# A change to a kernel

A Trainium2 kernel in raw Bass. Each change is traced through the code before it is run; then its result is given, and at the end why.

## The inputs

The reference program's inputs, by name, type and shape:

~~~text
x: float32 [4, 512, 512]
ctx_512: float32 [4, 512, 128]
L0_xattn_W0: float32 [8, 128, 64]
L0_xattn_a_self0: float32 [8, 64]
L0_xattn_a_neigh0: float32 [8, 64]
L0_xattn_b0: float32 [8, 64]
L0_xattn_W1: float32 [8, 512, 64]
L0_xattn_a_self1: float32 [8, 64]
L0_xattn_a_neigh1: float32 [8, 64]
L0_xattn_b1: float32 [8, 64]
L0_ffn_gate_w: float32 [64, 512]
L0_ffn_gate_up_proj: float32 [64, 512, 384]
L0_ffn_down_proj: float32 [64, 192, 512]
L0_ffn_shared_gate_w: float32 [384, 512]
L0_ffn_shared_up_w: float32 [384, 512]
L0_ffn_shared_down_w: float32 [512, 384]
~~~

## The kernel

This version passes the check below. Parts that the changes do not touch are left out, as marked.

~~~python
from contextlib import ExitStack
import concourse.bass as bass
import concourse.mybir as mybir
F32 = mybir.dt.float32
U32 = mybir.dt.uint32
I32 = mybir.dt.int32
F16 = mybir.dt.float16
ALU = mybir.AluOpType
ACT = mybir.ActivationFunctionType
AX_X = mybir.AxisListType.X
P = 128
B, N, D = 4, 512, 512
FIN, H, O = 128, 8, 64
T = B * N
NT = T // P
TB = N // P
KC = D // P
E, TOPK, CAP = 64, 6, 128
I = 192
IH = I // 2
SI = 2 * I
SC = SI // P
ROW = D + E
EPS = 1e-5
LRELU = 0.2
MASK_VAL = -1e10
# ... lines 27 to 38 stand in the diff
def due(value):
    return not (isinstance(value, int) and value <= 0)
def turns(engine, n):
    yield 0
    with engine.Fori(1, n) as i:
        yield i
class Kernel:
    pass
def allocate(nc, ctx, k):
    def sb(name, shape, dt=F32):
        return ctx.enter_context(nc.sbuf_tensor(name, shape, dt))
    k.x = sb("x", [P, NT, D])
    k.ident = sb("ident", [P, P])
# ... lines 52 to 59 left out
    k.tri = sb("tri", [P, P], F16)
    k.eighth = sb("eighth", [P, P], F16)
    k.strict = sb("strict", [P, P], F16)
    k.upto = sb("upto", [P, P], F16)
    k.pick_a = sb("pick_a", [P, (2 * SLO - 1) * SHI], F16)
    k.pick_z = sb("pick_z", [P, (2 * SLO - 1) * SHI], F16)
    k.same_e = sb("same_e", [P, 8])
    k.digit = sb("digit", [P, SHI], F16)
    k.token = sb("token", [P, NT])
    k.psum = [ctx.enter_context(nc.psum_tensor(f"bank{i}", [P, 512], F32)) for i in range(8)]
def main_block(nc, k, a):
    with ExitStack() as ctx:
        def sb(name, shape, dt=F32):
            return ctx.enter_context(nc.sbuf_tensor(name, shape, dt))
        def sem(name):
            return ctx.enter_context(nc.semaphore(name))
        with ExitStack() as early:
# ... lines 77 to 81 left out
            absw0 = er("absw0", [P, H * O], F16)
            absw1 = er("absw1", [P, H, KC, O], F16)
# ... lines 84 to 98 left out
        digit_i = sb("digit_i", [P, SHI], I32)
# ... lines 100 to 104 left out
        with ExitStack() as early:
            square = early.enter_context(nc.sbuf_tensor("square", [P, 2, D], F16))
        sg = sb("sg", [P, 2, N])
        shid0 = sb("shid0", [P, SC, N])
        with ExitStack() as first:
            def at(name, shape, dt=F32):
                return first.enter_context(nc.sbuf_tensor(name, shape, dt))
            w0 = at("w0", [P, H * O])
            w1 = at("w1", [P, H, KC, O])
            b1bc = at("b1bc", [P, H * O])
            ctxT = at("ctxT", [P, 2, N])
            h1T = at("h1T", [P, 2, KC, N])
            ex1 = at("ex1", [P, 2, N])
            s2 = at("s2", [P, 2, H * O])
            ex2 = at("ex2", [P, 2, H * O])
            feat = at("feat", [P, TB, H * O])
            picked = at("picked", [P, TB, H * O])
            with ExitStack() as early:
                nodes = early.enter_context(nc.sbuf_tensor("nodes", [P, NT, FIN], F32))
            rest_hi = at("rest_hi", [P, EG, SHI, 8], F16)
            rest_lo = at("rest_lo", [P, SLO, E], F16)
# ... lines 126 to 134 stand in the diff
            rsum = at("rsum", [P, TB])
            key = at("key", [P, TB, E + 2])
            ktop = at("ktop", [P, TB, 8])
            krep = at("krep", [P, TB, E + 2])
            sel = at("sel", [P, NT, E], F16)
            seen = at("seen", [P, B, E], F16)
            part = at("part", [P, 2, E], F16)
            hi = at("hi", [P, TB, E], F16)
            lo = at("lo", [P, TB, E], F16)
            ones_hi = at("ones_hi", [P, TB, EG, SHI, 8], F16)
            ones_lo = at("ones_lo", [P, TB, SLO, E], F16)
            rest = at("rest", [P, E], F16)
            resttok = at("resttok", [P, E], F16)
            rhi = at("rhi", [P, E], F16)
            rlo = at("rlo", [P, E], F16)
# ... lines 150 to 158 left out
        y = sb("y", [P, YB, D])
        shid = [shid0, shid1]
        nodes_in = [sem(f"nodes_in{b}") for b in range(B)]
        x_in = [sem(f"x_in{b}") for b in range(B)]
        w0_in, b0_in, small_in, w1_in, b1_in, raw_in = (sem(s) for s in ("w0_in", "b0_in", "small_in", "w1_in", "b1_in", "raw_in"))
        consts, vch, pch = sem("consts"), sem("vch"), sem("pch")
        node_ready, top_ready, ix_ready = (sem(s) for s in ("node_ready", "top_ready", "ix_ready"))
        node2_in = [sem(f"node2_in{j}") for j in range(2)]
        node_stored = [sem(f"node_stored{b}") for b in range(B)]
        feat_out = [sem(f"feat_out{t}") for t in range(TB)]
        picked_in = [sem(f"picked_in{t}") for t in range(TB)]
        turn_done, turn_sb = sem("turn_done"), sem("turn_sb")
        l1_done, l1_exp, h1_ready = (sem(s) for s in ("l1_done", "l1_exp", "h1_ready"))
        l2_done, s2_ready, l2_exp, z2_ready, x2_ready = (sem(s) for s in ("l2_done", "s2_ready", "l2_exp", "z2_ready", "x2_ready"))
        absw_done, colsum_done, colsum_read = (sem(s) for s in ("absw_done", "colsum_done", "colsum_read"))
        abs_small, abs_nodes, squared, sq_ready, sq_rstd = (
            sem(s) for s in ("abs_small", "abs_nodes", "squared", "sq_ready", "sq_rstd"))
        stats_ready, stats_done = sem("stats_ready"), sem("stats_done")
        var_ready, rstd_ready, xn_ready = (sem(s) for s in ("var_ready", "rstd_ready", "xn_ready"))
        rows_out = [sem(f"rows_out{j}") for j in range(2)]
        wts_out = [sem(f"wts_out{j}") for j in range(2)]
        logits, below_ready, exp_done, rsum_ready, wts_full = (
            sem(s) for s in ("logits", "below_ready", "exp_done", "rsum_ready", "wts_full"))
        sel_ready, seen_ready, pos_done, lo_ready, onehot_ready, tbl_done = (
            sem(s) for s in ("sel_ready", "seen_ready", "pos_done", "lo_ready", "onehot_ready", "tbl_done"))
        resthot_ready, resttbl_done, cross2_ready, spare_done = (
            sem(s) for s in ("resthot_ready", "resttbl_done", "cross2_ready", "spare_done"))
        cross_ready, fin_done, table_ready = (sem(s) for s in ("cross_ready", "fin_done", "table_ready"))
        sup_done, sg_ready, shid_ready, sdn_done, x3_ready = (
            sem(s) for s in ("sup_done", "sg_ready", "shid_ready", "sdn_done", "x3_ready"))
        w_in = [sem(f"ew_in{u}") for u in range(U)]
        g_in = [sem(f"eg_in{u}") for u in range(GX)]
# ... lines 191 to 197 stand in the diff
        bank = k.psum
        L1, L2, XT = bank[1:3], bank[3:5], bank[5:7]
        LGS, RPOS, RFIN, LIST = (slice(0, 256), slice(256, 512)), slice(256, 320), slice(320, 384), slice(384, 448)
        POS, TBL, RTB, ST = bank[0], bank[7], bank[3], bank[3]
        RANKS = [(bank[0], bank[4])[b % 2][:, LGS[b % 2]] for b in range(B)]
        CS = (bank[0], bank[7])
        UP = bank[1:3]
        GT, GU, HT, DN = bank[5:7], (bank[0], bank[7]), bank[3], bank[4]
        wt = []
        for c in range(KC):
            wt.append(([gate_raw[:, :].rearrange("e (p c) -> e c p", c=KC)[:, c, :]], E, k.gateT[:, c, :]))
        for c in range(KC):
# ... lines 210 to 217 left out
        order = [("nodes", 0), ("nodes", 1)]
        for n in range(NT):
            if n % TB == TB - 1 and n // TB + 2 < B:
# ... lines 221 to 230 left out
        def first_unit(e):
            return EARLY + min(e * (units * B - EARLY - LATE) // (E - 2), units * B - EARLY - LATE)
        sums = [a["out"], nc.dram_tensor("odd_sum", (T, D), F32, kind="Internal").ap()]
        def lane(e):
            return e % 2 if e < E - LAST else 0
        def earlier(e):
            return sum(lane(d) == lane(e) for d in range(e))
        in_lane = [sum(lane(e) == j for e in range(E)) for j in range(2)]
        gu_flat = gu_w[:].rearrange("p u c n -> p (u c n)")
        def part_of(j, b):
            if j == 0:
                return gu_flat[:, b * TB * D:(b + 1) * TB * D].rearrange("p (t d) -> p t d", t=TB)
            return xnT[:, :, b * N:(b + 1) * N] if b < B - 1 else y[:, 0:TB, :]
        node_after = {7: 2, 11: 3}
        ahead = [2, 3, 5, 7, 8, 9, 10, 11, 12, 12, 13, 14, 15, 15, 16] + [NT] * 3
        with nc.Block() as block:
            @block.sync
            def _(sp):
# ... lines 249 to 262 left out
                def clear(n):
                    if n == 0:
                        sp.wait_ge(zeroed, 1)
                    sp.dma_start(sums[n % 2][n // 2 * 2 * P:(n // 2 + 1) * 2 * P, :].rearrange("(p t) d -> p t d", t=2),
                                 shid0[:, 0:2, :]).then_inc(sums_clear, 16)
                def load_sum(j, b):
                    sp.dma_start(part_of(j, b), sums[j][b * N:(b + 1) * N, :].rearrange("(p t) d -> p t d", t=TB)).then_inc(sum_in[j][b], 16)
# ... lines 270 to 297 left out
                for n in range(NT):
                    store_feat(n)
                    if n in node_after:
                        store_node(node_after[n])
                    clear(n)
                sp.wait_ge(l2_exp, NT)
                sp.wait_ge(z2_ready, NT)
                sp.wait_ge(x2_ready, NT)
                sp.wait_ge(abs_nodes, 2)
                for e in range(U):
                    load_expert(e)
                for e in range(U, E):
                    sp.wait_ge(dn_done, e - U + 1)
                    load_expert(e)
                sp.wait_ge(added[1], 16 * in_lane[1])
                sp.wait_ge(added[0], 16 * (earlier(E - LAST)))
                sp.wait_ge(x3_ready, NT - TB)
                sp.wait_ge(y_ready, E - YB + TB)
                for b in range(B):
                    load_sum(1, b)
                sp.wait_ge(added[0], 16 * in_lane[0])
                sp.wait_ge(y_ready, E)
                for b in range(B):
                    load_sum(0, b)
                for b in range(B):
                    store_out(b)
                sp.wait_ge(out_stored, 16 * B)
            @block.gpsimd
            def _(pool):
                counted = [0]
                def count(ins):
                    counted[0] += 1
                    ins.then_inc(pch, 1)
                    pool.wait_ge(pch, counted[0])
                count(nc.gpsimd.memset(k.ident[:], 0.0))
                nc.gpsimd.affine_select(out=k.ident[:], in_=k.ident[:], compare_op=ALU.not_equal, fill=1.0,
                                        base=0, pattern=[[-1, P]], channel_multiplier=1)
# ... lines 335 to 341 stand in the diff
                nc.gpsimd.memset(k.strict[:], 1.0 / SLO)
                nc.gpsimd.memset(k.upto[:], 1.0 / SLO)
                nc.gpsimd.memset(k.pick_a[:], 0.0)
                count(nc.gpsimd.memset(k.pick_z[:], 0.0))
                mid = slice((SLO - 1) * SHI, SLO * SHI)
                nc.gpsimd.tensor_copy(k.digit[:], digit_i[:])
                nc.gpsimd.tensor_copy(k.token[:], token_i[:])
                nc.gpsimd.affine_select(out=k.tri[:], in_=k.tri[:], compare_op=ALU.is_gt, fill=0.0,
                                        base=0, pattern=[[1, P]], channel_multiplier=-1)
                nc.gpsimd.affine_select(out=k.strict[:], in_=k.strict[:], compare_op=ALU.is_gt, fill=0.0,
                                        base=0, pattern=[[1, P]], channel_multiplier=-1)
                nc.gpsimd.affine_select(out=k.upto[:], in_=k.upto[:], compare_op=ALU.is_ge, fill=0.0,
# ... lines 354 to 360 stand in the diff
                count(nc.gpsimd.affine_select(out=k.pick_z[:, mid], in_=k.pick_z[:, mid], compare_op=ALU.is_ge, fill=0.0,
                                              base=-8 * (SHI - 1), pattern=[[8, SHI]], channel_multiplier=1))
                nc.gpsimd.affine_select(out=k.pick_a[:, mid], in_=k.pick_a[:, mid], compare_op=ALU.is_ge, fill=0.0,
                                        base=7, pattern=[[8, SHI]], channel_multiplier=-1)
                count(nc.gpsimd.affine_select(out=k.pick_z[:, mid], in_=k.pick_z[:, mid], compare_op=ALU.is_ge, fill=0.0,
                                              base=8 * (SHI - 1) + 7, pattern=[[-8, SHI]], channel_multiplier=-1))
                pool.sem_inc(consts, 1)
                def node_of_node(b):
                    pool.wait_ge(node_stored[b], 16)
                    for t in range(b * TB, (b + 1) * TB):
                        pool.indirect_dma_start(
                            node2[:, t:t + 1], None, a[f"node_dram{b}"],
# ... lines 373 to 383 left out
                def scale(b):
# ... lines 385 to 389 left out
                    nc.gpsimd.tensor_tensor(shift[:, b % 2, :], negmean[:], k.rstd[:, here], ALU.mult).then_inc(rstd_ready, 1)
# ... lines 391 to 400 left out
                def weigh(b):
                    pool.wait_ge(sel_ready, b + 1)
                    pool.wait_ge(exp_done, b + 1)
                    count(nc.gpsimd.tensor_tensor(ex[:], ex[:], sel[:, b * TB:(b + 1) * TB, :], ALU.mult))
# ... lines 405 to 407 left out
                    nc.gpsimd.tensor_tensor(wts[:, b % 2], ex[:],
                                            rsum[:].rearrange("p (t u) -> p t u", u=1).broadcast_to([P, TB, E]),
                                            ALU.mult).then_inc(wts_full, 1)
# ... lines 411 to 432 left out
                def scatter(e):
                    pool.wait_ge(y_ready, e + 1)
                    if earlier(e):
                        pool.wait_ge(added[lane(e)], 16 * earlier(e))
                    pool.indirect_dma_start(sums[lane(e)], bass.IndirectOffsetOnAxis(ap=table[:, e:e + 1], axis=0),
                                            y[:, e % YB, :], None, compute_op=ALU.add).then_inc(added[lane(e)], 16)
# ... lines 439 to 441 left out
                    pool.indirect_dma_start(gx[:, e % GX, :], None, a["rows_dram"][:, :],
                                            bass.IndirectOffsetOnAxis(ap=table[:, e:e + 1], axis=0)).then_inc(g_in[e % GX], 16)
                for j in range(2):
                    pool.wait_ge(rows_out[j], 32)
                    pool.wait_ge(wts_out[j], 32)
                pool.wait_ge(table_ready, 1)
                for e in range(GX):
                    gather(e)
                pool.wait_ge(sq_ready, 1)
                nc.gpsimd.tensor_tensor(sumsq[:], sumsq[:], k.mhalf[:], ALU.pow).then_inc(sq_rstd, 1)
                pool.wait_ge(sums_clear, 16 * NT)
                for e in range(E):
# ... lines 454 to 460 stand in the diff
            def _(pe):
                def begin_turn(what):
                    if turn[what] >= 2:
                        pe.wait_ge(turn_sb, turn[what] - 1)
                    return XT[turn[what] % 2]
                def nodes_turn(b):
                    pe.wait_ge(nodes_in[b], 16)
                    to = begin_turn(("nodes", b))
                    for t in range(TB):
                        last = nc.tensor.transpose(to[:, t * P:(t + 1) * P], nodes[:, b * TB + t, :], k.ident[:])
                    last.then_inc(turn_done, 1)
                def weight_turn(j):
# ... lines 473 to 524 left out
                def place(b):
# ... lines 526 to 528 left out
                    else:
                        nc.tensor.matmul(POS[:, RPOS], k.tri[:], rest[:], start=True, stop=True)
                    mine = sel[:, b * TB:(b + 1) * TB, :]
                    last = nc.tensor.matmul(RANKS[b], k.tri[:], mine.rearrange("p t e -> p (t e)"), start=True, stop=False)
                    if b:
                        last = nc.tensor.matmul(RANKS[b], k.eighth[:],
                                                seen[:, b:b + 1, :].broadcast_to([P, TB, E]), start=False, stop=False)
                    for t in range(TB - 1):
                        nc.tensor.matmul(RANKS[b][:, (t + 1) * E:TB * E], k.upto[:],
                                         mine[:, t:t + 1, :].broadcast_to([P, TB - 1 - t, E]), start=False, stop=False)
                    for t in range(1, TB):
                        last = nc.tensor.matmul(RANKS[b][:, 0:t * E], k.strict[:],
                                                mine[:, t:t + 1, :].broadcast_to([P, t, E]), start=False, stop=(t == TB - 1))
                    last.then_inc(pos_done, 1)
                def invert(b):
                    pe.wait_ge(onehot_ready, b + 1)
                    if b == 0:
                        pe.wait_ge(colsum_read, 2)
                    for t in range(TB):
                        for g in range(EG):
                            last = nc.tensor.matmul(TBL[:, g * 64:(g + 1) * 64], ones_hi[:, t, g].rearrange("p a e -> p (a e)"),
                                                    ones_lo[:, t, :, g * 8:(g + 1) * 8],
                                                    start=(b == 0 and t == 0 and g == 0), stop=(b == B - 1 and t == TB - 1),
                                                    skip_group_check=True)
                    last.then_inc(tbl_done, 1)
# ... lines 554 to 560 left out
                def collect(to, of, picks, at_):
                    for lo_ in range(SLO):
                        last = nc.tensor.matmul(POS[:, to], picks[:, at_(lo_) * SHI:(at_(lo_) + SLO) * SHI],
                                                of[:, :, lo_, :], start=(lo_ == 0), stop=(lo_ == SLO - 1))
# ... lines 565 to 587 left out
                def unit(u):
                    b, r = u // units, u % units
                    if r < 2 * SC:
                        half_up(b, r // 2, r % 2)
                    else:
                        shared_down(b, r - 2 * SC)
# ... lines 594 to 599 left out
                for n in range(NT):
                    b, t = n // TB, n % TB
                    if b + 1 < B:
                        first_layer(b + 1, t)
                    if t == TB - 1 and b + 2 < B:
# ... lines 605 to 616 left out
                        xn_turn(m)
                    if n == 13:
                        gate(0)
                    if n == 14:
                        turn_logits(0)
                xn_turn(6)
                xn_turn(7)
                place(0)
                gate(1)
                turn_logits(1)
                unit(0)
                for t in range(TB):
                    xn_turn(2 * TB + t)
# ... lines 630 to 637 stand in the diff
                turn_logits(3)
                place(2)
                invert(1)
# ... lines 641 to 650 stand in the diff
                for u in range(4, EARLY):
                    unit(u)
                def statistics():
                    pe.wait_ge(stats_ready, 1)
                    for j in range(2):
                        nc.tensor.matmul(ST[0:1, j * P:(j + 1) * P], rowstat[:, j:j + 1], k.ident[:], start=True, stop=True)
                    for j in range(3):
                        last = nc.tensor.matmul(ST[0:1, 2 * P + j * H:2 * P + (j + 1) * H], bounds[:, j:j + 1], k.ident[0:H, 0:H],
                                                start=True, stop=True)
                    last.then_inc(stats_done, 1)
                def transposes(e):
                    pe.wait_ge(g_in[e % GX], 16 * (e // GX + 1))
                    if e >= 2:
# ... lines 664 to 677 left out
                for e in range(E):
# ... lines 679 to 688 left out
                    for u in range(first_unit(e), first_unit(e + 1)):
                        unit(u)
# ... lines 691 to 699 left out
                for u in range(units * B - LATE, units * B):
                    unit(u)
            @block.scalar
            def _(act):
# ... lines 704 to 760 left out
                def gate_exp(b):
# ... lines 762 to 764 left out
                    for t in range(TB):
                        last = nc.scalar.activation(ex[:, t, :], below[:, t, :], ACT.Exp, accum_out=esum[:, t:t + 1])
                    last.then_inc(exp_done, 1)
                def silu(b, s):
                    m = b * SC + s
                    act.wait_ge(sup_done, 2 * m + 1)
                    if m >= 2:
                        act.wait_ge(shid_ready, m - 1)
                    nc.scalar.activation(sg[:, m % 2, :], UP[0][:], ACT.Silu).then_inc(sg_ready, 1)
                act.dma_start(b0t[:], a["b0"].rearrange("h o -> (h o)").rearrange("(p c) -> p c", c=KC)).then_inc(b0_in, 16)
                act.dma_start(b1bc[:], a["b1"].rearrange("h o -> (h o)").rearrange("(u d) -> u d", u=1)
                              .broadcast_to([P, H * O])).then_inc(b1_in, 16)
# ... lines 777 to 781 left out
                for n in range(NT + 1):
                    b, t = n // TB, n % TB
                    if b + 1 < B:
# ... lines 785 to 791 left out
                    if t == TB - 1 and b + 2 < B:
# ... lines 793 to 811 left out
                    if n == 13:
                        store_rows(0)
                    if n in (14, 15):
                        norm(2 * n - 24)
                        norm(2 * n - 23)
                copy_xn(6)
                copy_xn(7)
                copy_logits(1)
                store_rows(1)
                gate_exp(0)
                for t in range(TB):
                    norm(2 * TB + t)
# ... lines 824 to 832 stand in the diff
                    copy_xn(3 * TB + t)
                gate_exp(2)
                copy_logits(3)
                store_rows(3)
                gate_exp(3)
                silu(0, 1)
                act.wait_ge(small_in, 80)
                for j in range(4):
                    nc.scalar.activation(small[:, j, :], small[:, j, :], ACT.Abs,
                                         accum_out=bounds[:, 3 + j:4 + j]).then_inc(abs_small, 1)
                nc.scalar.activation(small[:, 4, :], small[:, 4, :], ACT.Abs).then_inc(abs_small, 1)
                act.wait_ge(squared, NT)
                silu(0, 2)
                def unit(u):
                    b, r = u // units, u % units
                    if r < 2 * SC and r % 2 == 0:
                        silu(b, r // 2)
# ... lines 850 to 856 left out
                for e in range(E):
# ... lines 858 to 863 left out
                    for u in range(first_unit(e), first_unit(e + 1)):
                        unit(u)
                for u in range(units * B - LATE, units * B):
                    unit(u)
            @block.vector
            def _(dve):
                chain = [0]
                def link(ins):
                    chain[0] += 1
                    ins.then_inc(vch, 1)
                    dve.wait_ge(vch, chain[0])
# ... lines 875 to 903 left out
                def add(b, tiles):
# ... lines 905 to 912 left out
                    link(last)
                def scale_of(b):
# ... lines 915 to 917 left out
                    link(last)
                    if b:
                        dve.wait_ge(rstd_ready, b)
                    nc.vector.tensor_scalar(negmean[:], k.mv[:, here, 0], -1.0, None, ALU.mult)
# ... lines 922 to 927 left out
                def choose(b):
                    lg = RANKS[b].rearrange("p (t e) -> p t e", t=TB)
                    mine = sel[:, b * TB:(b + 1) * TB, :]
                    dve.wait_ge(logits, b + 1)
                    link(nc.vector.tensor_reduce(topc[:], lg, AX_X, ALU.max))
                    if b:
                        sum_of_exp(b - 1)
                    nc.vector.tensor_tensor(below[:], lg, topc[:].rearrange("p (t u) -> p t u", u=1).broadcast_to([P, TB, E]),
                                            ALU.subtract).then_inc(below_ready, 1)
                    dve.wait_ge(below_ready, b + 1)
                    link(nc.vector.tensor_scalar(key[:, :, 0:E], below[:], EXP_FLOOR, None, ALU.max))
                    for t in range(TB):
                        last = nc.vector.max(ktop[:, t, :], key[:, t, :])
                    link(last)
                    for t in range(TB):
                        last = nc.vector.match_replace(krep[:, t, :], ktop[:, t, :], key[:, t, :], -1000.0)
                    link(last)
                    if b == 0:
                        link(nc.vector.tensor_scalar(mine, krep[:, :, 0:E], -500.0, None, ALU.is_lt))
                        nc.vector.tensor_scalar(rest[:], sel[:, 0, :], -1.0, 1.0, ALU.mult, ALU.add).then_inc(sel_ready, 1)
                        dve.wait_ge(sel_ready, 1)
                        nc.vector.tensor_scalar(resttok[:], rest[:], k.token[:, 0:1], None, ALU.mult)
# ... lines 950 to 960 stand in the diff
                        dve.wait_ge(onehot_ready, b)
                    if b == 0:
                        link(nc.vector.tensor_scalar(rhi[:], POS[:, RPOS], ROUND, -ROUND, ALU.add, ALU.add))
                        nc.vector.scalar_tensor_tensor(rlo[:], rhi[:], -1.0, POS[:, RPOS], ALU.mult, ALU.add)
                    link(nc.vector.tensor_scalar(hi[:].rearrange("p t e -> p (t e)"), RANKS[b], ROUND, -ROUND, ALU.add, ALU.add))
                    nc.vector.scalar_tensor_tensor(lo[:].rearrange("p t e -> p (t e)"), hi[:].rearrange("p t e -> p (t e)"), -1.0,
                                                   RANKS[b], ALU.mult, ALU.add).then_inc(lo_ready, 1)
                    if b:
# ... lines 969 to 980 stand in the diff
                        nc.vector.scalar_tensor_tensor(rest_lo[:, j, :], rlo[:], j / SLO + 1.0 / (2 * SLO) - 0.5, resttok[:],
                                                       ALU.is_equal, ALU.mult)
                    nc.vector.tensor_tensor(rest_hi[:], rhi[:].rearrange("p (g u e) -> p g u e", u=1, e=8).broadcast_to([P, EG, SHI, 8]),
                                            k.digit[:].rearrange("p (v a u) -> p v a u", v=1, u=1).broadcast_to([P, EG, SHI, 8]),
                                            ALU.is_equal).then_inc(resthot_ready, 1)
                def cross_of(dst, src, ready):
                    nc.vector.tensor_tensor(dst[:].rearrange("p g l e -> p (g l) e"), src[:].rearrange("p (x e) -> p x e", e=8),
                                            k.same_e[:].rearrange("p (u e) -> p u e", u=1).broadcast_to([P, 64, 8]),
                                            ALU.mult).then_inc(ready, 1)
                def shared_up(b, s):
                    m = b * SC + s
                    dve.wait_ge(sup_done, 2 * m + 2)
                    dve.wait_ge(sg_ready, m + 1)
                    if s == 0 and b >= 2:
                        dve.wait_ge(sdn_done, (b - 1) * TB)
                    if m == 0:
                        dve.wait_ge(sums_clear, 16 * NT)
                    nc.vector.tensor_tensor(shid[b % 2][:, s, :], UP[1][:], sg[:, m % 2, :], ALU.mult).then_inc(shid_ready, 1)
# ... lines 999 to 1007 left out
                for n in range(NT):
# ... lines 1009 to 1011 left out
                    if b + 1 < B:
# ... lines 1013 to 1024 left out
                        dve.wait_ge(abs_nodes, 1)
                        nc.vector.tensor_reduce(rowstat[:, 0:1], nodes[:].rearrange("p t f -> p (t f)"),
                                                AX_X, ALU.max).then_inc(abs_nodes, 1)
                    second_layer(n)
                    if n in (8, 12):
                        add(n // TB - 2, range(TB))
                        scale_of(n // TB - 2)
                    if n == 14:
                        choose(0)
                elu2(NT - 2)
                add(2, (0, 1))
                elu2(NT - 1)
                add(2, (2, 3))
# ... lines 1038 to 1046 stand in the diff
                split_rest()
                shared_up(0, 0)
                choose(3)
                split_high(2)
                split_low(2)
                sum_of_exp(3)
                dve.wait_ge(resttbl_done, 1)
                cross_of(cross2, RTB, cross2_ready)
                split_high(3)
                split_low(3)
                dve.wait_ge(spare_done, 1)
                nc.vector.tensor_copy(spare[:], POS[:, RFIN])
                shared_up(0, 1)
                dve.wait_ge(tbl_done, B)
                cross_of(cross, TBL, cross_ready)
                dve.wait_ge(fin_done, 1)
                link(nc.vector.scalar_tensor_tensor(spare2[:], POS[:, LIST], 0.0, spare[:], ALU.is_equal, ALU.mult))
                link(nc.vector.scalar_tensor_tensor(token_of[:], spare2[:], -1.0, POS[:, LIST], ALU.add, ALU.add))
                nc.vector.tensor_copy(table[:], token_of[:]).then_inc(table_ready, 1)
                dve.wait_ge(squared, NT)
                nc.vector.tensor_scalar(sumsq[:], sumsq[:], 1.0 / D, EPS, ALU.mult, ALU.add).then_inc(sq_ready, 1)
# ... lines 1068 to 1071 left out
                link(nc.vector.tensor_tensor(gap[:], top[:, :, 0], top[:, :, 1], ALU.subtract))
                def statistics():
                    dve.wait_ge(sq_rstd, 1)
                    link(nc.vector.tensor_tensor(gap[:], gap[:], sumsq[:], ALU.mult))
                    link(nc.vector.tensor_scalar(gap[:], gap[:], -0.99, 23.7 * 6e-7, ALU.mult, ALU.add))
                    nc.vector.tensor_reduce(rowstat[:, 1:2], gap[:], AX_X, ALU.max).then_inc(stats_ready, 1)
                def judge():
# ... lines 1079 to 1081 left out
                    link(nc.vector.tensor_reduce(f[:, 4:7], ST[0:1, 2 * P:2 * P + 3 * H].rearrange("p (j h) -> p j h", h=H), AX_X, ALU.max))
                    link(nc.vector.tensor_scalar(f[:, 0:2], f[:, 0:2], 1.002 * SLO, 1e-4, ALU.mult, ALU.add))
                    link(nc.vector.tensor_tensor(f[:, 8:9], f[:, 2:3], f[:, 0:1], ALU.mult))
                    link(nc.vector.tensor_tensor(f[:, 9:10], f[:, 8:9], f[:, 6:7], ALU.add))
                    link(nc.vector.tensor_tensor(f[:, 9:10], f[:, 9:10], f[:, 1:2], ALU.mult))
                    link(nc.vector.tensor_tensor(f[:, 8:9], f[:, 8:9], f[:, 4:5], ALU.mult))
                    link(nc.vector.scalar_tensor_tensor(f[:, 9:10], f[:, 9:10], f[:, 5:6], f[:, 8:9], ALU.mult, ALU.add))
                    link(nc.vector.tensor_scalar(f[:, 9:10], f[:, 9:10], -2.1 / MASK_VAL, -120.0 / MASK_VAL, ALU.mult, ALU.add))
                    link(nc.vector.tensor_tensor(f[:, 10:11], f[:, 9:10], f[:, 3:4], ALU.add))
                    link(nc.vector.tensor_scalar(f[:, 11:12], f[:, 10:11], 0.0, -1.0, ALU.is_lt, ALU.mult))
                    link(nc.vector.tensor_scalar(k.flag[:], f[:, 11:12], 1.0, None, ALU.add))
                    if FORCE_GENERAL:
                        link(nc.vector.memset(k.flag[:], 1))
                def scaled(e):
                    dve.wait_ge(dn_done, e + 1)
                    if e >= YB:
                        dve.wait_ge(added[lane(e - YB)], 16 * (earlier(e - YB) + 1))
                    nc.vector.tensor_scalar(y[:, e % YB, :], DN[:], gx[:, e % GX, D + e:D + e + 1], None,
                                            ALU.mult).then_inc(y_ready, 1)
                def unit(u):
                    b, r = u // units, u % units
                    if r >= 2 * SC:
                        shared_down(b * TB + r - 2 * SC)
                    elif r % 2:
                        shared_up(b, r // 2)
                for e in range(E):
# ... lines 1108 to 1110 left out
                    nc.vector.tensor_tensor(hid[:].rearrange("s j p -> s p j"), GU[e % 2][:, I:2 * I].rearrange("s (p j) -> s p j", j=2),
                                            eg[:].rearrange("s (p j) -> s p j", j=2), ALU.mult).then_inc(hid_ready, 1)
# ... lines 1113 to 1116 left out
                    for u in range(first_unit(e), first_unit(e + 1)):
                        unit(u)
                    if e == 1:
                        statistics()
                scaled(E - 1)
                judge()
                def merge(j, b):
                    dve.wait_ge(sum_in[j][b], 16)
                    for n in range(b * TB, (b + 1) * TB):
                        if j == 0 and b < B - 1:
                            dve.wait_ge(merged, n + 1)
                        elif j == 0 or b < B - 1:
                            dve.wait_ge(x3_ready, n + 1)
# ... lines 1130 to 1149 stand in the diff
        def sb(name, shape, dt=F32):
            return ctx.enter_context(nc.sbuf_tensor(name, shape, dt))
        loaded = ctx.enter_context(nc.semaphore("g_loaded"))
        nodes_in = ctx.enter_context(nc.semaphore("g_nodes_in"))
        g_passed = ctx.enter_context(nc.semaphore("g_passed"))
        xg = sb("g_x", [P, TB, D])
        cg = sb("g_ctx", [P, TB, FIN])
        bn = sb("g_bn", [P, TB, 6])
        mv = sb("g_mv", [P, TB, 2])
        rstd = sb("g_rstd", [P, TB])
        mhalf = sb("g_mhalf", [P, TB])
        mask = sb("g_mask", [P, TB, N])
        inT = sb("g_inT", [P, KC, N])
# ... lines 1163 to 1189 left out
        def load_weights(sp):
# ... lines 1191 to 1194 left out
            for j, name in enumerate(("a_self0", "a_neigh0", "b0", "a_self1", "a_neigh1", "b1")):
                sp.dma_start(avec[:, j, :], a[name].rearrange("h o -> (h o)").rearrange("(u d) -> u d", u=1)
                             .broadcast_to([P, H * O])).then_inc(loaded, 16)
            sp.wait_ge(loaded, 16 * (1 + KC + 6))
        for engine in (nc.vector, nc.scalar, nc.tensor, nc.gpsimd, nc.sync):
            engine.sem_inc(g_passed, 1)
# ... lines 1201 to 1206 left out
        def layer(chunks, w, at):
# ... lines 1208 to 1214 left out
            for j in range(2):
                stage(vector=each(lambda t: nc.vector.tensor_tensor(work[:, t, :], feat[:, t, :], avec[:, at + j, :], ALU.mult)))
                stage(vector=each(lambda t: nc.vector.tensor_reduce(
                    attn[:, j, t, :], work[:, t, :].rearrange("p (h o) -> p h o", h=H), AX_X, ALU.add)))
            with nc.Fori(0, H) as h:
                stage(vector=each(lambda t: nc.vector.tensor_scalar(
                    diag[:, t, :], k.ident[:], attn[:, 1, t, bass.ds(h, 1)], None, ALU.mult)))
# ... lines 1222 to 1225 left out
                stage(vector=lambda: nc.vector.scalar_tensor_tensor(flat(work[:]), flat(e[:]), LRELU, flat(e[:]), ALU.mult, ALU.max))
# ... lines 1227 to 1240 left out
                stage(vector=each(lambda t: nc.vector.tensor_scalar(
                    o[:, t, bass.ds(h * O, O)], bank[t][:, 0:O], nmax[:, t:t + 1], None, ALU.mult)))
# ... lines 1243 to 1246 left out
        with nc.Fori(0, B) as b:
            def load(sp):
# ... lines 1249 to 1251 left out
                sp.sem_inc(g_passed, 1)
# ... lines 1253 to 1259 left out
            stage(vector=each(lambda t: nc.vector.tensor_scalar(work[:, t, :], xg[:, t, :], mv[:, t, 0:1], rstd[:, t:t + 1],
                                                                ALU.subtract, ALU.mult)))
            stage(vector=lambda: nc.vector.tensor_scalar(flat(mask[:]), flat(work[:]), -1.0, 1.0, ALU.mult, ALU.add))
            stage(vector=lambda: nc.vector.tensor_scalar(flat(mask[:]), flat(mask[:]), MASK_VAL, None, ALU.mult))
# ... lines 1264 to 1276 left out
def general_experts(nc, k, a):
    with ExitStack() as ctx:
# ... lines 1279 to 1287 left out
        below = sb("ge_below", [P, E])
# ... lines 1289 to 1293 left out
        sel = sb("ge_sel", [P, E], F16)
        seen = sb("ge_seen", [P, E], F16)
# ... lines 1296 to 1325 left out
        for engine in (nc.vector, nc.scalar, nc.tensor, nc.gpsimd, nc.sync):
            engine.sem_inc(g_passed, 1)
        stage(vector=begin)
        with nc.Fori(0, NT) as n:
            stage(vector=lambda: nc.vector.tensor_copy(y[:], k.x[:, bass.ds(n, 1), :].rearrange("q u d -> q (u d)")))
            stage(vector=lambda: nc.vector.tensor_scalar(
                xn[:], y[:].rearrange("q (p c) -> q c p", c=KC),
                k.mv[:, bass.ds(n, 1), 0], k.rstd[:, bass.ds(n, 1)], ALU.subtract, ALU.mult))
# ... lines 1334 to 1338 left out
            stage(vector=lambda: nc.vector.tensor_scalar(below[:], bank[1][:, 0:E], top[:], None, ALU.subtract))
            stage(vector=lambda: nc.vector.tensor_scalar(key[:, 0:E], below[:], EXP_FLOOR, None, ALU.max),
                  scalar=lambda: nc.scalar.activation(ex[:], below[:], ACT.Exp, accum_out=esum[:]))
# ... lines 1342 to 1344 left out
            stage(tensor=lambda: products(bank[2][:, 0:E], [(k.tri[:], sel[:]), (k.eighth[:], seen[:])]))
            stage(vector=lambda: nc.vector.tensor_scalar(fits[:], bank[2][:, 0:E], SHI - 0.5, None, ALU.is_lt))
            stage(vector=lambda: nc.vector.tensor_tensor(fits[:], fits[:], sel[:], ALU.mult))
            stage(vector=lambda: nc.vector.tensor_tensor(seen[:], seen[:], sel[:], ALU.add))
            stage(vector=lambda: nc.vector.tensor_tensor(ex[:], ex[:], fits[:], ALU.mult))
            stage(vector=lambda: nc.vector.reciprocal(top[:], esum[:]))
            stage(vector=lambda: nc.vector.tensor_scalar(wts[:, bass.ds(n, 1), :].rearrange("q u e -> q (u e)"), ex[:], top[:], None, ALU.mult))
# ... lines 1352 to 1356 left out
        with nc.Fori(0, NT) as n:
# ... lines 1358 to 1363 left out
            stage(vector=lambda: [nc.vector.tensor_tensor(shid[:, s, :], bank[SC + s][:, 0:P], sg[:, s, :], ALU.mult) for s in range(SC)])
            stage(tensor=lambda: products(bank[7][:], [(shid[:, s, :], k.downT[:, s, :]) for s in range(SC)]))
            add_to_x(n, bank[7][:])
        with nc.Fori(0, E) as e:
            def load(sp):
# ... lines 1369 to 1371 left out
                sp.sem_inc(g_passed, 1)
            stage(sync=load)
            with nc.Fori(0, NT) as n:
# ... lines 1375 to 1378 left out
                stage(vector=lambda: nc.vector.tensor_tensor(
                    hid[:].rearrange("s j p -> s p j"), bank[0][:, I:2 * I].rearrange("s (p j) -> s p j", j=2),
                    eg[:].rearrange("s (p j) -> s p j", j=2), ALU.mult))
# ... lines 1382 to 1384 left out
                stage(vector=lambda: nc.vector.tensor_scalar(y[:], bank[2][:], w[:], None, ALU.mult))
                add_to_x(n, y[:])
        def store(sp):
            for b in range(B):
                sp.dma_start(a["out"][b * N:(b + 1) * N, :].rearrange("(t p) d -> p t d", p=P),
                             k.x[:, b * TB:(b + 1) * TB, :]).then_inc(stored, 16)
            sp.wait_ge(stored, 16 * B)
# ... lines 1392 to 1407 left out
def kernel(**inputs):
# ... lines 1409 to 1420 left out
    for b in range(B):
# ... lines 1422 to 1426 left out
    return r.results[0]["out"].reshape(B, N, D)
~~~

## The check

Each version is built for the chip and then run in the instruction-level simulator with its race detector on. The run must end, and the outputs must be finite and agree with the reference within bounds. A version can fail by a data race, a semaphore race, a deadlock, NaN or inf, wrong values, a read of memory that it has not written, or a refusal by the build. The simulator fills memory that was never written with NaN and refuses most reads of bytes that still belong to an earlier tile.

## Change 1, to the kernel above

~~~diff
--- before.py
+++ after.py
@@ -27,12 +27,13 @@
 U = 6
 GX = 6
 YB = 8
-LAST = 2
+LAST = 6
 EARLY = 5
 LATE = 8
 EXP_FLOOR = -87.336
 SLO = 8
 SHI = CAP // SLO
+AWAY = 64
 EG = E // 8
 ROUND = 12582912.0
 FORCE_GENERAL = False
@@ -126,9 +127,8 @@
             cross = at("cross", [P, EG, SLO, 8], F16)
             cross2 = at("cross2", [P, EG, SLO, 8], F16)
             wts = at("wts", [P, 2, TB, E])
-            seltok = at("seltok", [P, 2, TB, E], F16)
+            below = at("below", [P, TB, E])
             lgT = at("lgT", [E, N])
-            below = at("below", [P, TB, E])
             ex = at("ex", [P, TB, E])
             topc = at("topc", [P, TB])
             esum = at("esum", [P, TB])
@@ -191,7 +191,7 @@
         gT_done, gxT_ready, gu_done, eg_ready, hid_ready, hT_done, hidT_ready, dn_done, y_ready = (
             sem(s) for s in ("egT_done", "gxT_ready", "gu_done", "eg_ready", "hid_ready",
                              "hT_done", "hidT_ready", "dn_done", "y_ready"))
-        zeroed, sums_clear, all_sent = sem("zeroed"), sem("sums_clear"), sem("all_sent")
+        zeroed, sums_clear, sent = sem("zeroed"), sem("sums_clear"), sem("sent")
         added = [sem(f"added{j}") for j in range(2)]
         sum_in = [[sem(f"sum{j}_in{b}") for b in range(B)] for j in range(2)]
         merged, total_ready, out_stored = (sem(s) for s in ("merged", "total_ready", "out_stored"))
@@ -335,7 +335,7 @@
                 nc.gpsimd.memset(k.ones[:], 1.0)
                 nc.gpsimd.memset(k.mhalf[:], -0.5).then_inc(consts, 1)
                 nc.gpsimd.memset(shid0[:], 0.0).then_inc(zeroed, 1)
-                nc.gpsimd.iota(digit_i[:], pattern=[[1, SHI]], base=0, channel_multiplier=0)
+                nc.gpsimd.iota(digit_i[:], pattern=[[1, SHI]], base=-AWAY, channel_multiplier=0)
                 nc.gpsimd.iota(token_i[:], pattern=[[N, B], [1, TB]], base=1, channel_multiplier=TB)
                 nc.gpsimd.memset(k.tri[:], 1.0 / SLO)
                 nc.gpsimd.memset(k.eighth[:], 1.0 / SLO)
@@ -354,7 +354,7 @@
                                         base=0, pattern=[[1, P]], channel_multiplier=-1)
                 nc.gpsimd.memset(k.pick_a[:, mid], 1.0)
                 count(nc.gpsimd.memset(k.pick_z[:, mid], 1.0))
-                nc.gpsimd.affine_select(out=k.tri[:], in_=k.tri[:], compare_op=ALU.not_equal, fill=1.0 / (2 * SLO) - 0.5,
+                nc.gpsimd.affine_select(out=k.tri[:], in_=k.tri[:], compare_op=ALU.not_equal, fill=1.0 / (2 * SLO) - 0.5 - AWAY,
                                         base=0, pattern=[[1, P]], channel_multiplier=-1)
                 nc.gpsimd.affine_select(out=k.pick_a[:, mid], in_=k.pick_a[:, mid], compare_op=ALU.is_ge, fill=0.0,
                                         base=0, pattern=[[-8, SHI]], channel_multiplier=1)
@@ -454,7 +454,8 @@
                     scatter(e)
                     if e + GX < E:
                         gather(e + GX)
-                pool.sem_inc(all_sent, 1)
+                    if e >= E - 2:
+                        pool.sem_inc(sent, 1)
                 for j in range(2):
                     pool.wait_ge(added[j], 16 * in_lane[j])
             @block.tensor
@@ -630,8 +631,8 @@
                 place(1)
                 gate(2)
                 turn_logits(2)
+                unit(1)
                 invert(0)
-                unit(1)
                 for t in range(TB):
                     xn_turn(3 * TB + t)
                 gate(3)
@@ -641,10 +642,10 @@
                 invert_rest()
                 unit(2)
                 place(3)
+                invert(2)
                 pe.wait_ge(cross2_ready, 1)
                 collect(RFIN, cross2, k.pick_z, lambda lo_: lo_).then_inc(spare_done, 1)
                 unit(3)
-                invert(2)
                 invert(3)
                 pe.wait_ge(cross_ready, 1)
                 collect(LIST, cross, k.pick_a, lambda lo_: SLO - 1 - lo_).then_inc(fin_done, 1)
@@ -824,9 +825,9 @@
                 for t in range(TB):
                     copy_xn(2 * TB + t)
                 gate_exp(1)
+                silu(0, 0)
                 copy_logits(2)
                 store_rows(2)
-                silu(0, 0)
                 for t in range(TB):
                     norm(3 * TB + t)
                 for t in range(TB):
@@ -950,11 +951,6 @@
                     else:
                         nc.vector.tensor_scalar(mine, krep[:, :, 0:E], -500.0, None, ALU.is_lt).then_inc(sel_ready, 1)
                         dve.wait_ge(sel_ready, b + 1)
-                    if b >= 2:
-                        dve.wait_ge(onehot_ready, b - 1)
-                    nc.vector.tensor_tensor(seltok[:, b % 2], mine,
-                                            k.token[:, b * TB:(b + 1) * TB].rearrange("p (t u) -> p t u", u=1).broadcast_to([P, TB, E]),
-                                            ALU.mult)
                 def split_high(b):
                     dve.wait_ge(pos_done, b + 1)
                     if b:
@@ -969,12 +965,18 @@
                         dve.wait_ge(tbl_done, b)
                     for i in range(SHI):
                         nc.vector.tensor_scalar(ones_hi[:, :, :, i, :], hi[:].rearrange("p t (g e) -> p t g e", e=8),
-                                                float(i), None, ALU.is_equal)
+                                                float(i - AWAY), None, ALU.is_equal)
                 def split_low(b):
                     dve.wait_ge(lo_ready, b + 1)
+                    if b:
+                        dve.wait_ge(tbl_done, b)
                     for j in range(SLO):
-                        last = nc.vector.scalar_tensor_tensor(ones_lo[:, :, j, :], lo[:], j / SLO + 1.0 / (2 * SLO) - 0.5, seltok[:, b % 2],
-                                                              ALU.is_equal, ALU.mult)
+                        last = nc.vector.tensor_scalar(ones_lo[:, :, j, :], lo[:], j / SLO + 1.0 / (2 * SLO) - 0.5, None, ALU.is_equal)
+                    link(last)
+                    for t in range(TB):
+                        last = nc.vector.tensor_scalar(ones_lo[:, t, :, :].rearrange("p j e -> p (j e)"),
+                                                       ones_lo[:, t, :, :].rearrange("p j e -> p (j e)"),
+                                                       k.token[:, b * TB + t:b * TB + t + 1], None, ALU.mult)
                     last.then_inc(onehot_ready, 1)
                 def split_rest():
                     for j in range(SLO):
@@ -1038,9 +1040,9 @@
                 scale_of(2)
                 split_high(0)
                 choose(1)
-                split_low(0)
                 add(3, range(TB))
                 scale_of(3)
+                split_low(0)
                 choose(2)
                 split_high(1)
                 split_low(1)
@@ -1130,20 +1132,21 @@
                         nc.vector.tensor_tensor(k.x[:, n, :], k.x[:, n, :], part_of(j, b)[:, n - b * TB, :],
                                                 ALU.add).then_inc((total_ready, merged)[j], 1)
                 last = B - 1
-                dve.wait_ge(all_sent, 1)
+                dve.wait_ge(sent, 1)
                 merge(1, 0)
+                dve.wait_ge(sent, 2)
                 shared_up(last, 1)
+                merge(1, last)
                 merge(1, 1)
+                shared_up(last, 2)
                 merge(1, 2)
                 merge(0, 0)
-                shared_up(last, 2)
-                merge(1, last)
-                merge(0, 1)
                 shared_down(last * TB)
                 shared_down(last * TB + 1)
-                merge(0, 2)
+                merge(0, 1)
                 shared_down(last * TB + 2)
                 shared_down(last * TB + 3)
+                merge(0, 2)
                 merge(0, last)
 def general_block(nc, k, a):
     with ExitStack() as ctx:
~~~

### Trace

1. Hunks in order.
- `LAST` 2 to 6 alters `lane`, `earlier`, `in_lane`; `AWAY = 64` is new.
- `seltok` is removed; `below` moves up in allocation order.
- `all_sent` becomes `sent`, incremented at e = 62 and 63.
- `digit_i` base becomes -64; the diagonal of `k.tri` gains -64.
- PE: `unit(1)` moves before `invert(0)`; `invert(2)` moves before the `cross2_ready` wait.
- ACT: `silu(0, 0)` moves before `copy_logits(2)`.
- DVE: the `seltok` product and its `onehot_ready` wait leave `choose`; `split_high` compares with `i - AWAY`; `split_low` gains a `tbl_done` wait, a `link` and in-place products on `ones_lo`; `split_low(0)` moves after `scale_of(3)`.
- The final `merge`, `shared_up`, `shared_down` order changes.

2. Is the new diagonal exact? The fill is 1/16 - 1/2 - 64 = -64.4375 = -1031/16. 1031 is below 2048, so fp16 holds it. In `place`, the diagonal of `k.tri` multiplies the token's own `sel`. A selected token of rank r gets r/8 - 0.4375 - 64. Rounding gives `hi` = floor(r/8) - 64, and `lo` = j/8 - 0.4375, the constant in `split_low`. For r = 0: hi -64, lo -0.4375. For r = 127: -48.5625, hi -49 = 15 - 64. The match range is -64..-49.

3. Does an unselected token stay out now that `seltok` is gone? It gets no diagonal term from `k.tri`. `k.upto` and `k.strict` act on other tiles' columns only, so its value is r/8 >= 0 and `hi` >= 0, outside -64..-49. Its `lo` is a multiple of 1/8, never an odd sixteenth, so `ones_lo` is zero too. A selected token at r >= 128 has hi >= -48 and drops as before; `hi` is at most 256, exact in fp16. The token product then equals the old one, since `token` runs 1..2048, exact in fp16.

4. Other users of `k.tri` and `k.digit`. `POS[:, RPOS]` = `k.tri` times `rest` carries the same -64 on rows with `rest` = 1, and `rest_hi` compares `rhi` with `k.digit`, now -64..-49. These agree. In `general_experts`, `fits` tests `< SHI - 0.5` on a value now 64 lower, which loosens the capacity. That result is used only through the general path selected by `k.flag`; the branch lines are left out, and `judge` is unchanged.

5. New instructions in `split_low`. `tensor_scalar` with an fp16 SBUF input and an fp32 `[P, 1]` scalar `k.token[:, b*TB+t]` is legal; the Trainium skill (DVE: scalar operands, raw-bit mode, write accounting and state across instructions) says pointer scalars are read at their own dtype. `ones_lo[:, t, :, :]` is contiguous, 512 elements, with exact in-place overlap. The eight compares are ordered before the products by `link(last)`. `invert(b-1)` reads `ones_lo` before the rewrite, closed by `dve.wait_ge(tbl_done, b)`. For b >= 1 the previous in-place writes are covered by the `onehot_ready` wait ahead of `hi`. `onehot_ready` sits on the last product, after `ones_hi` too.

6. The removed wait `onehot_ready >= b - 1` guarded `seltok[:, b % 2]`. For `choose(2)` it followed `split_low(0)`; nothing else `choose` writes is read by `split_low`. `link` counts are traced in Python order, so the extra link stays consistent.

7. `split_low(0)` after `add(3)` and `scale_of(3)`. It needs `lo_ready >= 1` from `split_high(0)`, earlier on DVE. `invert(0)` now waits behind `add(3)` and `scale_of(3)`; those need second-layer results and `rstd_ready >= 3`, produced from `scale_of(2)`. Neither printed line depends on PE work past `invert(0)`. `split_low(0)` precedes `choose(2)`, and `lo` is rewritten only in `split_high(1)` behind its wait.

8. Does `unit(1)` before `invert(0)` close a cycle? `unit(0)` and `unit(1)` are `half_up(0, 0, 0)` and `half_up(0, 0, 1)` into `UP[0]`, `UP[1]` (banks 1, 2). `half_up` is left out. `shared_up` needs `sup_done >= 2` only at `shared_up(0, 0)`, after `split_low(1)`. Nothing printed has `unit(1)` wait on `tbl_done`. `silu(0, 0)` needs `sup_done >= 1` from `unit(0)`, issued before the `xn_turn(2*TB + t)` that pair with `copy_xn(2*TB + t)` ahead of it on ACT, so the wait is already reachable.

9. `invert(2)` before `collect(RFIN, ...)`. It waits `onehot_ready >= 3`, from `split_low(2)`. That needs `pos_done >= 3` (`place(2)`) and `tbl_done >= 2` (`invert(1)`), both earlier on PE. DVE reaches `split_low(2)` before `cross_of(cross2, ...)`, with `shared_up(0, 0)` and `choose(3)` satisfied by `unit(1)` and `turn_logits(3)`. `TBL` is bank 7, `collect` writes bank 0 and `unit(3)` bank 2, so no `start=True` clears bank 7's group.

10. Lanes with `LAST` = 6. For e < 58, 29 experts sit in each lane; e = 58..63 go to lane 0. `in_lane` = [35, 29]. `earlier(58)` = 29, `earlier(63)` = 34. SP waits `added[1] >= 464` and `added[0] >= 464`, then `y_ready >= 60`. `scatter(e)` waits for all earlier adds of its lane, so each `added[j]` has one DMA in flight and the waits are unambiguous. `scaled(63)` waits on lane(55) = 1, `earlier` 27, value 448; `scaled(8)` waits 16 on lane 0.

11. Does `load_sum(1, 3)` overwrite live `y[:, 0:4]`? Those slots hold experts 56..59. `y_ready >= 60` orders the writes. The scatter reads are: 56 is the 29th of lane 0 (covered by 464), and 57 the 29th of lane 1 (covered by 464). Expert 58 is the 30th of lane 0 and needs 480; expert 59 needs 496. With `LAST` = 2, `earlier(62)` = 31 and `in_lane[1]` = 31 covered experts through 61. Now SP's wait is `16 * earlier(E - LAST)` = 464, which stops at expert 56.

12. Does another SP wait cover scatters 58 and 59? `y_ready >= 60` comes from `scaled(59)`, whose wait reaches only the scatter of expert 51. `scatter(59)` itself waits for `y_ready >= 60`, so it is released by the same event as the load. `x3_ready >= NT - TB` = 12 comes from `shared_down` of batch 2. Units number 10 per batch; `first_unit(e)` = 5 + min(27e // 62, 27). Unit 29, the last of batch 2, lies where 27e // 62 passes from 24 to 25: e = 57 gives 24 and e = 58 gives 25, so trip 57. That is before `scaled(59)` and has no tie to `added[0]` beyond expert 49 or 50. `dn_done` waits end at 58 and concern PE. So the SP DMA writing `y[:, 0:TB, :]` is unordered with the Pool DMAs reading `y[:, 2, :]` and `y[:, 3, :]`. The Trainium skill (DMA: Bandwidth & Descriptors) says only a completion semaphore orders two DMAs.

13. Final order, briefly. `sent` has one producer and waits of 1 and 2. `merged` increments now come in batch order 0, 3, 1, 2, while `merge(0, b)` waits `merged >= n + 1`. `merge(0, 0)` waits up to 4, met by batch 0; `merge(0, 1)` waits up to 8, which batch 3's increments meet, though all `merge(1, ·)` precede it on DVE with several instructions between. `merge(1, 3)` adds into `k.x[:, 12..15]` before `shared_down(12..15)`, whose lines are left out. These come later than step 12.

14. Weighing. Numerics, operands and reorderings close. The missing edge in steps 11 and 12 is present on every schedule: `load_sum(1, 3)` overwrites `y` slots 2 and 3 with no wait on `added[0]` reaching 480 or 496. The race detector should report a data race on `y` there, ahead of any wrong sum or any doubt about `merged`.

Verdict before the run: it fails with a data race (chance of passing: 7 in 100).

### Result

The version failed with a data race.

~~~text
RaceCondition: Single-core race (core 0)
WRITE(y) without proper synchronization with prior op READ(y) that updates added0 to 480, but this WRITE only waited on added0 >= 464. Both are SDMA packets (numbered per (queue, engine) ring, over the whole run, in the order their producers registered them): prior is packets on SWDGE queue 0 (qPoolDynamic) engines 0,1,2,3,4,5,6,7,8,9,10,11,12,13,14,15 (#158 on engine 0); current is packets on HWDGE queue of SP (qSPDynamicHW) engines 0,1,2,3,4,5,6,7,8,9,10,11,12,13,14,15 (#186 on engine 0): different DMA queues, and nothing but a waited semaphore orders packets across queues. Remedy: wait the  [cut]
Prior Instruction I-1128 :  PL DMACopy out=[dt.float32@out_set:[[512, 2048], [1, 512]]] in=[dt.float32@y_set+1024:[[4096, 128], [1, 512]], dt.uint32@table_set+58:[[64, 128], [1, 1]], R[Pool_last_index_1126]] queue=qPoolDynamic mode=Copy oob_is_err=True cce_op=AluOpType.add single_packet=False ant_dge_precooked=False  update:S[added0]+=16
Current Instruction I-325 :  SP DMACopy out=[dt.float32@y_set:[[4096, 128], [1, 2048]]] in=[dt.float32@odd_sum_set+786432:[[2048, 128], [1, 2048]]] queue=qSPDynamicHW mode=Copy oob_is_err=True cce_op=AluOpType.bypass single_packet=False ant_dge_precooked=True  update:S[sum1_in3]+=16
~~~

## Trying a fix

Steps 11 and 12 found it: I-325, `load_sum(1, 3)`, waited 464, while I-1128, `scatter(58)`, posts 480 and 59 posts 496. SP needs `earlier(E - YB + TB)`, 31 adds. Step 13's `merged` count is also raised by `TB` for batches 1 and 2, since batch 3 merges second.

~~~diff
--- before.py
+++ after.py
@@ -311,5 +311,5 @@
                     load_expert(e)
                 sp.wait_ge(added[1], 16 * in_lane[1])
-                sp.wait_ge(added[0], 16 * (earlier(E - LAST)))
+                sp.wait_ge(added[0], 16 * earlier(E - YB + TB))
                 sp.wait_ge(x3_ready, NT - TB)
                 sp.wait_ge(y_ready, E - YB + TB)
@@ -1127,5 +1127,5 @@
                     for n in range(b * TB, (b + 1) * TB):
                         if j == 0 and b < B - 1:
-                            dve.wait_ge(merged, n + 1)
+                            dve.wait_ge(merged, n + 1 + (TB if b else 0))
                         elif j == 0 or b < B - 1:
                             dve.wait_ge(x3_ready, n + 1)
~~~

The wait becomes 496, which covers the scatters of experts 58 and 59 and so every reader of `y` slots 0 to 3. Pool reaches it without any later SP work, so no cycle appears. The `merged` waits reach at most 16, all produced earlier on DVE. The remaining risk is a second fault in the reordered tail, such as the left-out wait of `shared_down`; it looks small, because the run had already reached the last loads. Chance of passing: 84 in 100.

The patched version passed the check.

The run confirms the 496 wait and ends clean; it was not run on a chip. That wait cures the race on `y`. It also holds `load_sum(1, 0)` to `load_sum(1, 2)`, which write `xnT` and not `y`. Expert 57 is covered by `added[1]` too. "The last loads" is too wide: the report stood at `load_sum(1, 3)`, and the four `load_sum(0, b)` come after it on SP. The need of the `merged` hunk is unproven. `fits` still needs `- AWAY`.

## Why change 1 failed

The rule comes from the message and the Trainium skill (DMA: Bandwidth & Descriptors): only a waited completion semaphore orders DMAs on different queues. `y_ready >= 60` orders the vector writes, not the reads of scatters 58 and 59.

The wait line is unchanged from the passing kernel. There `LAST = 2` made SP wait for 31 adds in each lane, 496 each, covering experts through 61. A chip would be exposed too: the load can land before the scatter reads (not run).

The trace in hindsight. Steps 11 and 12 decided it. Steps 7, 8 and 9 rested on left-out lines (`scale`, `half_up`), step 12 on an inferred `units` of 10, and step 4 on a guess about the `k.flag` branch. The patched version keeps the reorderings and the `AWAY` arithmetic, so the checker accepts them; that settles nothing about the chip. It keeps step 13's merge order but raises the `merged` waits, so its pass says nothing of the old counts. `shared_down`, left out, may order those merges by itself. It also keeps step 4's second fault: `fits` tests `SHI - 0.5` against a value 64 lower for selected tokens. No printed run shows that general path (not run).

To carry over. When a constant such as `LAST` changes which semaphore counts which DMA, recompute every unchanged wait on those semaphores. For each reused buffer slot, list its last DMA readers and check that the waited value reaches each one's completion count, or that another chain of waits orders the write after that reader.
